# A change to a kernel

A Trainium2 kernel in raw Bass. Each change is traced through the code before it is run; then its result is given, and at the end why.

## The inputs

From the reference program:

~~~python
kernel_name = 'mk_prb_d1_jaxref_r8_01c802'
~~~

The reference program's inputs, by name, type and shape:

~~~text
L0_attn_x: float32 [32, 256, 128]
L0_attn_wq: float32 [128, 1024]
L0_attn_wk: float32 [128, 256]
L0_attn_wv: float32 [128, 256]
L0_attn_wr: float32 [128, 64]
L0_attn_wo: float32 [1024, 128]
L0_ffn_Win: float32 [128, 64]
L0_ffn_bin_: float32 [64]
L0_ffn_W1: float32 [64, 16]
L0_ffn_b1: float32 [64, 16]
L0_ffn_W2: float32 [64, 16]
L0_ffn_b2: float32 [64]
L0_ffn_Wout: float32 [64, 128]
L0_ffn_bout: float32 [128]
~~~

## The kernel

This version passes the check below. Parts that the changes do not touch are left out, as marked.

~~~python
import concourse.bass as bass
from concourse import mybir
from contextlib import ExitStack
import numpy as np
B, N, E = 32, 256, 128
NH, NKV, D, ND = 16, 4, 64, 4
HP = NH // 2
NB = N // 128
F = D // 2
GH = 128 // F
NG = NH // GH
M, INNER = 64, 16
SCALE = float(D) ** -0.5
BIG = 1.0e9
EPS = 1.0e-5
ROUND = 12582912.0
TURN = 6.283185
RING = 4
PARTS = 3
HC = INNER // 2
C_ID, C_BEFORE, C_ROW, C_FREQ, C_COLS = 0, 128, 256, 768, 768 + 2 * NG * 128
def shape_constants():
    c = np.zeros((128, C_COLS), np.float32)
    row, col = np.arange(128)[:, None], np.arange(128)[None, :]
    c[:, C_ID:C_ID + 128] = row == col
    c[:, C_BEFORE:C_BEFORE + 128] = row < col
    for half in range(2):
        r = 64 * half + row % 64
        c[:, C_ROW + 128 * half:C_ROW + 128 * half + 128] = r == col
        c[:, C_ROW + 256 + 128 * half:C_ROW + 384 + 128 * half] = np.where(r < col, -BIG, 0.0)
    freq = 1.0 / 10000.0 ** (np.arange(0, D, 2, dtype=np.float64) / D)
    left = (freq / (2 * np.pi)).astype(np.float32)
    for part in range(PARTS):
        piece = (left.view(np.uint32) & np.uint32(0xFFFF0000)).view(np.float32)
        left = left - piece
        for s in range(2):
            for h in range(NH):
                at = C_FREQ + NG * 128 * s + 128 * (h // GH) + F * (h % GH)
                c[2 * NH * part + NH * s + h, at:at + F] = piece
    return c
def routed_attention_block(nc, x, wq, wk, wv, wr, wo, Win, bin_, W1, b1, W2, b2, Wout, bout, consts, out):
    fp32, bf16 = mybir.dt.float32, mybir.dt.bfloat16
    ALU, ACT, AX = mybir.AluOpType, mybir.ActivationFunctionType, mybir.AxisListType
    ctx = ExitStack()
    with ctx:
        def sb(name, shape, dt=fp32):
            return ctx.enter_context(nc.sbuf_tensor(name, shape, dt))
        def sem(name):
            return ctx.enter_context(nc.semaphore(name))
        cst = sb("cst", [128, C_FREQ])
        ident = cst[:, C_ID:C_ID + 128]
        ident_bf = sb("ident_bf", [128, 128], bf16)
        before_bf = sb("before_bf", [128, 128], bf16)
        ones_bf = sb("ones_bf", [128, 128], bf16)
        row_bf = sb("row_bf", [128, 2, 128], bf16)
        later_bf = sb("later_bf", [128, 2, 2, 128], bf16)
        freq_bf = sb("freq_bf", [PARTS * 2 * NH, 2, NG * 128], bf16)
        quarter = sb("quarter", [128, 1])
        eps = sb("eps", [128, 1])
        wq_sb = sb("wq_sb", [128, NH * D])
        wq_rot = sb("wq_rot", [128, NH * D])
        wk_two = sb("wk_two", [128, NKV, 2, D])
        wk_rot = sb("wk_rot", [128, NKV, 2, D])
        wv_sb = sb("wv_sb", [128, NKV * D])
        wr_sb = sb("wr_sb", [128, NH * ND])
        wo_sb = sb("wo_sb", [128, HP, E])
        win_two = sb("win_two", [128, 2, M])
        wout_two = sb("wout_two", [128, E])
        w2_out = sb("w2_out", [128, HC, E])
        bin_sb = sb("bin_sb", [128, 1])
        b2_sb = sb("b2_sb", [128, 1])
        w1_in = sb("w1_in", [128, INNER])
        b1_in = sb("b1_in", [128, INNER])
        w2_in = sb("w2_in", [128, INNER])
        w1_sb = sb("w1_sb", [128, HC])
        b1_sb = sb("b1_sb", [128, HC])
        w2_sb = sb("w2_sb", [128, HC])
        bout_in = sb("bout_in", [128, 1])
        bias_col = sb("bias_col", [128, 1])
        outT = sb("outT", [128, N])
        st = sb("st", [128, B * NB, 6])
        mean = sb("mean", [128, B * NB])
        rstd = sb("rstd", [128, B * NB])
        va, vb, vc = (sb(n, [128, B * NB]) for n in ("va", "vb", "vc"))
        x_ln = sb("x_ln", [128, 2, NB, E])
        x_out = sb("x_out", [128, 2, NB, E])
        xn = sb("xn", [128, NB, E])
        xnT = sb("xnT", [128, 2, N])
        lg = sb("lg", [128, NB * NH, ND])
        ge0 = sb("ge0", [128, NB * NH, 3])
        ge1 = sb("ge1", [128, NB * NH, 2])
        ge2 = sb("ge2", [128, NB * NH, 1])
        win = sb("win", [128, NB * NH, ND])
        mem = sb("mem", [128, NB * NH, ND])
        mem_bf = sb("mem_bf", [128, NB * NH, ND], bf16)
        low = sb("low", [128, NB * NH, 1])
        slot = sb("slot", [128, 2, NB * NH, ND])
        sel = sb("sel", [128, NB * NH, 2, ND])
        sv = sb("sv", [128, NB * NH, 2])
        se = sb("se", [128, NB * NH, 2])
        smax = sb("smax", [128, NB * NH, 1])
        ssum = sb("ssum", [128, NB * NH, 1])
        wslot = sb("wslot", [128, 2, NB, NH, 2])
        pos_bf = sb("pos_bf", [128, NB, 2, NH], bf16)
        posT = sb("posT", [PARTS * 2 * NH, N], bf16)
        code = sb("code", [64, 2, 2, 2 * N], bf16)
        code_pair = sb("code_pair", [128, 4, 2, 2 * N], bf16)
        whole = sb("whole", [128, 2 * N])
        cs = sb("cs", [128, 2, NG, 2, 2 * N])
        pair_cs = sb("pair_cs", [128, 2, 2, 2 * N])
        prod_q = sb("prod_q", [128, 2, 2, 2 * N])
        prod_k = sb("prod_k", [128, 2, 2 * N])
        rot = sb("rot", [128, 4, 2, 2 * N])
        k_sb = sb("k_sb", [128, 2, 2, N])
        later = sb("later", [128, 2, 512])
        merged = sb("merged", [128, 2, 3 * 512])
        neg_max = sb("neg_max", [128, 2, 8])
        total = sb("total", [128, RING, 4])
        exp0 = sb("exp0", [128, 2, 384])
        recip0 = sb("recip0", [128, 2, 2])
        coef1 = sb("coef1", [128, 2, 2])
        scaled = sb("scaled", [128, 2, 384])
        probs = sb("probs", [128, 2, 384])
        probsT = sb("probsT", [128, 4, 384])
        v_sb = sb("v_sb", [128, 2, NB, NKV * D])
        yT = sb("yT", [128, 2, HP, N])
        sT = sb("sT", [128, 2, N])
        hT = sb("hT", [128, HC, N])
        freq_in = pair_cs[0:PARTS * 2 * NH, :, :, :].rearrange("p r c i -> p (r c i)")[:, 0:2 * NG * 128]
        wk_in = prod_q[:, 0, 0, 0:NKV * D]
        spare = [yT[:, :, :, :].rearrange("p q h n -> p (q h n)"), merged[:, :, :].rearrange("p m j -> p (m j)"),
                 exp0[:, :, :].rearrange("p r j -> p (r j)")]
        def pb(name):
            return ctx.enter_context(nc.psum_tensor(name, [128, 512], fp32))
        p_sum, p_alt = (ctx.enter_context(nc.psum_tensor(name, [128, 2, 512], fp32)) for name in ("p_sum", "p_alt"))
        p_exp, p_qk, p_misc, p_pt = (pb(n) for n in ("p_exp", "p_qk", "p_misc", "p_pt"))
        score_banks = [p_sum[:, 0], p_sum[:, 1], p_alt[:, 0], p_alt[:, 1]]
        consts_in, gate_in, weights_in = sem("consts_in"), sem("gate_in"), sem("weights_in")
        x_rest_in = [sem(f"x_rest_in{q}") for q in range(3)]
        norm_step, std_ready = sem("norm_step"), sem("std_ready")
        norm_sync, weights_made, consts_made = sem("norm_sync"), sem("weights_made"), sem("consts_made")
        zeroed, stats_read = sem("zeroed"), sem("stats_read")
        ffn_step, bias_mm, bias_made = sem("ffn_step"), sem("bias_mm"), sem("bias_made")
        x_ln_in = [sem("x_ln_in0"), sem("x_ln_in1")]
        x_out_in = [sem("x_out_in0"), sem("x_out_in1")]
        stored = [sem("stored0"), sem("stored1")]
        xn_made, xnT_mm, xnT_made = sem("xn_made"), sem("xnT_mm"), sem("xnT_made")
        logits_mm, logits_made, sT_made = sem("logits_mm"), sem("logits_made"), sem("sT_made")
        route_step, mem_made, slot_made, slot_exp = sem("route_step"), sem("mem_made"), sem("slot_made"), sem("slot_exp")
        diff_made, wslot_made = sem("diff_made"), sem("wslot_made")
        pos_mm, pos_sel, pos_made = sem("pos_mm"), sem("pos_sel"), sem("pos_made")
        code_mm, code_made = sem("code_mm"), sem("code_made")
        posT_mm, posT_made = sem("posT_mm"), sem("posT_made")
        v_mm, v_made = sem("v_mm"), sem("v_made")
# ... lines 155 to 157 left out
        rot_made = sem("rot_made")
        code_in = [sem(f"code_in{r}") for r in range(4)]
        pair_cs_in = [sem("pair_cs_in0"), sem("pair_cs_in1")]
        scores_mm, later_kept, scores_merged, max_made = sem("scores_mm"), sem("later_kept"), sem("scores_merged"), sem("max_made")
# ... lines 162 to 164 left out
        y_mm, yT_made = sem("y_mm"), sem("yT_made")
        relu_made = sem("relu_made")
        pe_waited, dve_waited, pool_waited = sem("pe_waited"), sem("dve_waited"), sem("pool_waited")
        out_mm, outT_made, out_tr, out_read = sem("out_mm"), sem("outT_made"), sem("out_tr"), sem("out_read")
        GATE_LOADS = 1 + 2 * 2
        WEIGHT_LOADS = 6 + 4 * 2
        SPARE_SEQS = (16, 12, B - 2 - 16 - 12)
        x_tok = x.rearrange("b (n p) e -> p b n e", p=128)
        out_tok = out.rearrange("b (n p) e -> p b n e", p=128)
        def wait(eng, s, value):
            if not (isinstance(value, int) and value <= 0):
                eng.wait_ge(s, value)
        def first(b):
            return isinstance(b, int) and b == 0
        def loads_of(b, par):
            return b * 8 + (16 - 8 * par)
        def body(eng, steps, prologue):
            prologue()
            steps(0, 0, True, True)
            with eng.Fori(0, (B - 4) // 2) as i:
                steps(i * 2 + 1, 1, True, True)
                steps(i * 2 + 2, 0, True, True)
            steps(B - 3, 1, True, True)
            steps(B - 2, 0, True, False)
            steps(B - 1, 1, False, False)
        def placed(b, hp):
            return code_in[hp % 4], 32 * (b * 2 + hp // 4 + 1)
        block = ctx.enter_context(nc.Block())
        @block.sync
        def _(sp):
            def load_ln(nb, par):
                wait(sp, xn_made, nb - 1)
                sp.dma_start(x_ln[:, par], x_tok[:, bass.ds(nb, 1)]).then_inc(x_ln_in[par], 16)
            def store(b, par):
                sp.wait_ge(out_read, b + 1)
                sp.dma_start(out_tok[:, bass.ds(b, 1)], x_out[:, par]).then_inc(stored[par], 16)
            def load_out(b, par):
                if not (isinstance(b, int) and b <= 1):
                    sp.wait_ge(stored[par], loads_of(b - 2, par))
                sp.dma_start(x_out[:, par], x_tok[:, bass.ds(b, 1)]).then_inc(x_out_in[par], 16)
            def place(b, hp, par):
                H, r = b * HP + hp, hp % 4
                wait(sp, scores_mm, 3 * H - 9)
                if hp == 0:
                    sp.wait_ge(code_made, 2 * b + 2)
                for h in range(2):
                    head = 2 * hp + h
                    sp.dma_start(code_pair[64 * h:64 * h + ND, r], code[ND * head:ND * head + ND, par]).then_inc(code_in[r], 16)
            def replicate(b, hp, par):
                H, r = b * HP + hp, hp % 2
                wait(sp, q_prod, H - 1)
                wait(sp, k_prod, H - 1)
                if hp == 0:
                    sp.wait_ge(first_table_made, 2 * b + 2)
                if hp == GH // 2:
                    sp.wait_ge(table_made, 2 * b + 2)
                for h in range(2):
                    rows = cs[64 * (hp % 2) + F * h:64 * (hp % 2) + F * h + F, par, hp // 2]
                    for half in range(2):
                        to = 64 * h + F * half
                        sp.dma_start(pair_cs[to:to + F, r], rows).then_inc(pair_cs_in[r], 16)
            def prologue():
                sp.dma_start(cst[:, :], consts[:, 0:C_FREQ]).then_inc(consts_in, 16)
                sp.dma_start(freq_in, consts[0:PARTS * 2 * NH, C_FREQ:C_COLS]).then_inc(consts_in, 16)
                load_ln(0, 0)
                load_ln(1, 1)
                col = lambda v: v.rearrange("(m o) -> m o", o=1)
                halves = (slice(0, 64), slice(64, 128))
                sp.dma_start(wr_sb[:, :], wr).then_inc(gate_in, 16)
                for half, rows in enumerate(halves):
                    sp.dma_start(win_two[:, half, :], Win).then_inc(gate_in, 16)
                    sp.dma_start(bin_sb[rows, :], col(bin_)).then_inc(gate_in, 16)
                sp.dma_start(wk_in, wk).then_inc(weights_in, 16)
                sp.dma_start(wq_sb[:, :], wq).then_inc(weights_in, 16)
                sp.dma_start(wv_sb[:, :], wv).then_inc(weights_in, 16)
                for rows in halves:
                    for dst, src in ((w1_in, W1), (b1_in, b1), (w2_in, W2), (wout_two, Wout)):
                        sp.dma_start(dst[rows, :], src).then_inc(weights_in, 16)
                sp.dma_start(bout_in[:, :], col(bout)).then_inc(weights_in, 16)
                sp.dma_start(b2_sb[0:64, :], col(b2)).then_inc(weights_in, 16)
                sp.dma_start(wo_sb[:, :, :], wo.rearrange("(h p) e -> p h e", p=128)).then_inc(weights_in, 16)
                at = 2
                for room, seqs, landed in zip(spare, SPARE_SEQS, x_rest_in):
                    sp.dma_start(room[:, 0:seqs * N].rearrange("p (t n e) -> p t n e", t=seqs, n=NB), x_tok[:, at:at + seqs]).then_inc(landed, 16)
                    at += seqs
                sp.dma_start(x_out[:, 0], x_tok[:, 0:1]).then_inc(x_out_in[0], 16)
                sp.wait_ge(zeroed, 1)
                replicate(0, 0, 0)
                replicate(0, 1, 0)
                place(0, 0, 0)
                replicate(0, 2, 0)
                place(0, 1, 0)
            def steps(b, par, more, more2):
                if more2:
                    load_ln(b + 2, par)
                place(b, 3, par)
                replicate(b, 3, par)
                replicate(b, 4, par)
                place(b, 2, par)
                replicate(b, 5, par)
                place(b, 4, par)
                replicate(b, 6, par)
                place(b, 5, par)
                replicate(b, 7, par)
                if more:
                    place(b + 1, 0, 1 - par)
                    replicate(b + 1, 0, 1 - par)
                place(b, 7, par)
                place(b, 6, par)
                if more:
                    place(b + 1, 1, 1 - par)
                    replicate(b + 1, 1, 1 - par)
                    replicate(b + 1, 2, 1 - par)
                if not first(b):
                    store(b - 1, 1 - par)
                if more:
                    load_out(b + 1, 1 - par)
            body(sp, steps, prologue)
            sp.wait_ge(out_read, B)
            sp.dma_start(out_tok[:, B - 1:B], x_out[:, (B - 1) % 2]).then_inc(stored[(B - 1) % 2], 16)
            sp.wait_ge(stored[0], 16 * (B // 2))
            sp.wait_ge(stored[1], 16 * (B // 2))
        @block.tensor
        def _(pe):
            mm = nc.tensor.matmul
            def transpose_x(nb, par):
                pe.wait_ge(xn_made, nb + 1)
                wait(pe, out_read, nb - 2)
                if isinstance(nb, int) and 1 <= nb <= 2:
                    pe.wait_ge(v_made, nb)
                for blk in range(NB):
                    last = nc.tensor.transpose(p_misc[:, 128 * blk:128 * blk + 128], xn[:, blk, :], ident)
                last.then_inc(xnT_mm, 1)
            def logits(nb, par):
                pe.wait_ge(xnT_made, nb + 1)
                for blk in range(NB):
                    mm(p_misc[:, 64 * blk:64 * blk + 64], xnT[:, par, 128 * blk:128 * blk + 128], wr_sb[:, :],
                       start=True, stop=True)
                mm(p_misc[:, 128:384], win_two[:, :, :].rearrange("p a m -> p (a m)"), xnT[:, par],
                   start=True, stop=True).then_inc(logits_mm, 1)
            def values(nb, par):
                pe.wait_ge(frac_made, NG * (nb + 1))
                for blk in range(NB):
                    last = mm(p_misc[:, 256 * blk:256 * blk + 256], xnT[:, par, 128 * blk:128 * blk + 128],
                              wv_sb[:, :], start=True, stop=True)
                last.then_inc(v_mm, 1)
            def positions(nb, par):
                pe.wait_ge(mem_made, nb + 1)
                pe.wait_ge(logits_made, nb + 1)
                pe.wait_ge(sT_made, nb + 1)
                m = mem_bf[:, :, :].rearrange("p (n h) d -> p n (h d)", n=NB)
                mm(p_misc[:, 0:64], before_bf[:, :], m[:, 0], start=True, stop=True)
                mm(p_misc[:, 64:128], ones_bf[:, :], m[:, 0], start=True, stop=False)
                mm(p_misc[:, 64:128], before_bf[:, :], m[:, 1], start=False, stop=True).then_inc(pos_mm, 1)
            def codes(nb, par):
                pe.wait_ge(slot_made, nb + 1)
                pe.wait_ge(pos_sel, nb + 1)
                pe.sem_inc(pe_waited, 1)
                for s in range(2):
                    for blk in range(NB):
                        at = 256 * s + 128 * blk
                        last = nc.tensor.transpose(p_misc[0:64, at:at + 128], slot[:, s, NH * blk:NH * blk + NH, :].rearrange("p h d -> p (h d)"), ident)
                last.then_inc(code_mm, 1)
            def transpose_positions(nb):
                pe.wait_ge(pos_made, nb + 1)
                pe.wait_ge(code_made, 2 * nb + 2)
                for part in range(PARTS):
                    for blk in range(NB):
                        last = mm(p_misc[2 * NH * part:2 * NH * part + 2 * NH, 128 * blk:128 * blk + 128],
                                  pos_bf[:, blk].rearrange("p s h -> p (s h)"), ident_bf[:, :], start=True, stop=True)
                last.then_inc(posT_mm, 1)
            def turn(nb, t, to=p_misc):
                if t == 0:
                    pe.wait_ge(posT_made, nb + 1)
                if to is p_misc:
                    wait(pe, frac_made, NG * nb + t)
                for s in range(2):
                    last = mm(to[:, 256 * s:256 * s + 256], freq_bf[:, s, 128 * t:128 * t + 128], posT[:, :], start=True, stop=True)
                last.then_inc(turn_mm, 1)
            def project_q(b, hp, par):
                H = b * HP + hp
                pe.wait_ge(xnT_made, b + 1)
                if hp % 2 == 0:
                    pe.wait_ge(k_kept, b * NKV + hp // 2 + 1)
                else:
                    pe.wait_ge(q_prod, H)
                mm(p_qk[:, 0:256], wq_sb[:, 128 * hp:128 * hp + 128], xnT[:, par], start=True, stop=True)
                mm(p_qk[:, 256:512], wq_rot[:, 128 * hp:128 * hp + 128], xnT[:, par], start=True, stop=True).then_inc(q_mm, 1)
            def project_k(b, kv, par):
                pe.wait_ge(xnT_made, b + 1)
                wait(pe, q_prod, b * HP + 2 * kv)
                mm(p_qk[:, 0:256], wk_two[:, kv].rearrange("p a d -> p (a d)"), xnT[:, par], start=True, stop=True)
                mm(p_qk[:, 256:512], wk_rot[:, kv].rearrange("p a d -> p (a d)"), xnT[:, par],
                   start=True, stop=True).then_inc(k_mm, 1)
            def scores(b, hp, part):
                H, r = b * HP + hp, hp % 4
                if part == 0:
                    landed, value = placed(b, hp)
                    pe.wait_ge(landed, value)
                    pe.wait_ge(rot_made, 2 * H + 2)
                wait(pe, scores_merged, 3 * H + part - 1)
                bank = (p_sum, p_alt)[(hp + part) % 2]
                for s in (part,) if part < 2 else (0, 1):
                    for factor in (code_pair, rot):
                        for h in range(2):
                            rows = slice(64 * h, 64 * h + 64)
                            if part < 2:
                                to, q, key = bank[:, h, :], factor[rows, r, 0, 256 * s + 128:256 * s + 256], factor[rows, r, 1, :]
                            else:
                                to = bank[:, h, :].rearrange("p (t s j) -> p t s j", t=2, s=2)[:, :, s]
                                q = factor[rows, r, 0, 256 * s:256 * s + 128]
                                key = factor[rows, r, 1, :].rearrange("p (t j) -> p t j", t=2)[:, :, 0:128]
                            mm(to, q, key, start=(factor is code_pair), stop=False)
                    for half in range(2):
                        for h in range(2):
# ... lines 380 to 386 left out
            def transpose_probs(b, g, mixed):
                G = b * NH + g
                pe.wait_ge(probs_made, G + 1)
                wait(pe, pt_made, G)
                wait(pe, yT_made, b * HP + mixed)
                for j in range(3):
                    last = nc.tensor.transpose(p_pt[:, 128 * j:128 * j + 128], probs[:, g % 2, 128 * j:128 * j + 128], ident)
                last.then_inc(pt_mm, 1)
            def mix_values(b, hp, par, turned):
                H, vs = b * HP + hp, slice(D * (hp // 2), D * (hp // 2) + D)
                pe.wait_ge(pt_made, b * NH + turned)
                pe.wait_ge(v_made, b + 1)
                wait(pe, yT_made, H)
                for blk, at, cols in ((0, slice(0, 256), slice(0, 256)), (1, slice(128, 256), slice(256, 384))):
                    for h in range(2):
                        last = mm(p_pt[64 * h:64 * h + 64, at], v_sb[:, par, blk, vs], probsT[:, (2 * hp + h) % 4, cols],
                                  start=(blk == 0), stop=(blk == 1))
                last.then_inc(y_mm, 1)
            def project_out(b, par, part, more):
# ... lines 406 to 412 left out
                for n in range(*((0, 5), (5, 10), (10, HC + HP))[part]):
                    features, weights = (hT[:, n, :], w2_out[:, n, :]) if n < HC else (yT[:, par, n - HC, :], wo_sb[:, n - HC, :])
                    last = mm(p_misc[:, 0:256], weights, features, start=(n == 0), stop=(n == HC + HP - 1))
                if part == 2:
                    last.then_inc(out_mm, 1)
            def transpose_out(b):
                pe.wait_ge(outT_made, b + 1)
                for blk in range(NB):
                    last = nc.tensor.transpose(p_misc[:, 256 + 128 * blk:384 + 128 * blk], outT[:, 128 * blk:128 * blk + 128], ident)
                last.then_inc(out_tr, 1)
            def prologue():
                pe.wait_ge(consts_in, 32)
                transpose_x(0, 0)
                pe.wait_ge(gate_in, 16 * GATE_LOADS)
                logits(0, 0)
                pe.wait_ge(consts_made, 7)
                positions(0, 0)
                codes(0, 0)
                transpose_positions(0)
                for t in range(NG):
                    turn(0, t, score_banks[t])
                pe.wait_ge(weights_in, 16 * WEIGHT_LOADS)
                values(0, 0)
                mm(p_pt[:, 0:1], wout_two[0:64, :], b2_sb[0:64, :], start=True, stop=True).then_inc(bias_mm, 1)
                pe.wait_ge(weights_made, 6)
                project_k(0, 0, 0)
                project_q(0, 0, 0)
                project_q(0, 1, 0)
                project_k(0, 1, 0)
                transpose_x(1, 1)
                logits(1, 1)
                pe.wait_ge(bias_made, 1)
# ... lines 445 to 544 left out
            def finish(b, par):
                mix_values(b - 1, 4, 1 - par, 10)
                scores(b - 1, 7, 2)
                transpose_probs(b - 1, 10, 5)
                transpose_probs(b - 1, 11, 5)
                mix_values(b - 1, 5, 1 - par, 12)
                transpose_probs(b - 1, 12, 6)
                transpose_probs(b - 1, 13, 6)
                mix_values(b - 1, 6, 1 - par, 14)
                transpose_probs(b - 1, 14, 7)
                transpose_probs(b - 1, 15, 7)
                mix_values(b - 1, 7, 1 - par, 16)
            body(pe, steps, prologue)
            finish(B, 0)
            for part in range(3):
                project_out(B - 1, (B - 1) % 2, part, False)
            transpose_out(B - 1)
        @block.scalar
        def _(act):
            fn = nc.scalar.activation
            def keep_xT(nb, par):
                act.wait_ge(xnT_mm, nb + 1)
                wait(act, q_mm, HP * (nb - 1))
                fn(xnT[:, par], p_misc[:, 0:256], ACT.Copy).then_inc(xnT_made, 1)
            def root(tiles, turn):
                act.wait_ge(norm_sync, turn)
                fn(vc[:, tiles], vb[:, tiles], ACT.Sqrt, bias=eps[:, 0:1]).then_inc(std_ready, 1)
            def keep_logits(nb, par):
                act.wait_ge(logits_mm, nb + 1)
                wait(act, wslot_made, nb)
                fn(lg[:, :, :].rearrange("p a d -> p (a d)"), p_misc[:, 0:128], ACT.Copy).then_inc(logits_made, 1)
                wait(act, relu_made, HC * (nb - 1))
                fn(sT[:, par], p_misc[:, 128:384], ACT.Identity, bias=bin_sb[:, 0:1]).then_inc(sT_made, 1)
            def keep_values(nb, par):
                act.wait_ge(v_mm, nb + 1)
                wait(act, y_mm, HP * (nb - 1))
                fn(v_sb[:, par].rearrange("p n d -> p (n d)"), p_misc[:, :], ACT.Copy).then_inc(v_made, 1)
            def slot_exps(nb):
                act.wait_ge(diff_made, nb + 1)
                wait(act, wslot_made, nb)
                fn(se[:, :, :], sv[:, :, :], ACT.Exp).then_inc(slot_exp, 1)
            def keep_codes(nb, par):
                act.wait_ge(code_mm, nb + 1)
                for r in range(4):
                    wait(act, code_in[r], 64 * (nb - 1))
                fn(code[:, par, 0, :], p_misc[0:64, :], ACT.Copy, scale=-1.0, bias=1.0).then_inc(code_made, 1)
                fn(code[:, par, 1, :], p_misc[0:64, :], ACT.Copy, scale=-BIG).then_inc(code_made, 1)
            def keep_positions(nb):
                act.wait_ge(posT_mm, nb + 1)
                wait(act, turn_mm, NG * nb)
                fn(posT[:, :], p_misc[0:PARTS * 2 * NH, 0:256], ACT.Copy).then_inc(posT_made, 1)
            def keep_whole(nb, t, angle=p_misc):
                act.wait_ge(turn_mm, NG * nb + t + 1)
                wait(act, frac_made, NG * nb + t)
                fn(whole[:, :], angle[:, :], ACT.Copy, bias=ROUND).then_inc(whole_made, 1)
            def absolutes(nb, par, t):
                act.wait_ge(frac_made, NG * nb + t + 1)
                fn(cs[:, par, t, 0, :], cs[:, par, t, 1, :], ACT.Abs).then_inc(abs_made, 1)
            def trig(nb, par):
                act.wait_ge(abs_made, NG * (nb + 1))
                for groups, done in ((slice(0, 1), first_table_made), (slice(1, NG), table_made)):
                    cos, sin = cs[:, par, groups, 0, :], cs[:, par, groups, 1, :]
                    fn(cos, cos, ACT.Sin, bias=quarter[:, 0:1], scale=-TURN).then_inc(done, 1)
                    fn(sin, sin, ACT.Sin, scale=-TURN).then_inc(done, 1)
            def relu(b, par, c):
                if c == 0:
                    act.wait_ge(sT_made, b + 1)
                    wait(act, out_mm, b)
                fn(hT[:, c], sT[:, par], ACT.Relu, bias=b1_sb[:, c:c + 1], scale=w1_sb[:, c:c + 1]).then_inc(relu_made, 1)
            def keep_later(b, hp, part):
                C = 3 * (b * HP + hp) + part
                act.wait_ge(scores_mm, C + 1)
                wait(act, scores_merged, C - 1)
                fn(later[:, (hp + part) % 2].rearrange("p (h j) -> p h j", h=2), (p_sum, p_alt)[(hp + part) % 2][:, :, 256:512], ACT.Copy).then_inc(later_kept, 1)
            def exps(b, g, s):
                G, r, h = b * NH + g, g % RING, g % 2
                H, m = b * HP + g // 2, (g // 2) % 2
                act.wait_ge(max_made, 2 * H + 2)
                if s == 0:
                    wait(act, scaled_made, 2 * (G - 1))
                    wait(act, coef1_step, 2 * (G - RING) + 1)
                    to = exp0[:, g % 2]
                else:
                    wait(act, probs_made, G)
                    to = p_exp[:, 0:384]
                near, far = 1024 + 256 * h + 128 * s, 512 * s + 256 * h
                fn(to[:, 128:384], merged[:, m, far:far + 256], ACT.Exp,
                   bias=neg_max[:, m, 2 * s + h:2 * s + h + 1], accum_out=total[:, r, 2 + s:3 + s])
                fn(to[:, 0:128], merged[:, m, near:near + 128], ACT.Exp,
                   bias=neg_max[:, m, 4 + 2 * h + s:5 + 2 * h + s], accum_out=total[:, r, s:s + 1]).then_inc((exp0_made, exp1_made)[s], 1)
            def keep_probsT(b, g):
                G = b * NH + g
                act.wait_ge(pt_mm, G + 1)
                wait(act, y_mm, b * HP + g // 2 - 1)
                fn(probsT[:, g % 4], p_pt[:, 0:384], ACT.Copy).then_inc(pt_made, 1)
            def keep_k(b, kv):
                act.wait_ge(k_mm, b * NKV + kv + 1)
                wait(act, k_prod, b * HP + 2 * kv - 2)
                fn(k_sb[:, kv % 2].rearrange("p c n -> p (c n)"), p_qk[:, :], ACT.Copy).then_inc(k_kept, 1)
            def keep_yT(b, hp, par):
                act.wait_ge(y_mm, b * HP + hp + 1)
                if hp == 0:
                    wait(act, out_mm, b - 1)
                fn(yT[:, par, hp], p_pt[:, 0:256], ACT.Copy).then_inc(yT_made, 1)
            def keep_outT(b):
                act.wait_ge(out_mm, b + 1)
                wait(act, out_tr, b)
                fn(outT[:, :], p_misc[:, 0:256], ACT.Identity, bias=bias_col[:, 0:1]).then_inc(outT_made, 1)
            def prologue():
                root(slice(0, 2 * NB), 1)
                keep_xT(0, 0)
                keep_logits(0, 0)
                slot_exps(0)
                keep_codes(0, 0)
                keep_positions(0)
                for t in range(NG):
                    keep_whole(0, t, score_banks[t])
                    absolutes(0, 0, t)
                keep_values(0, 0)
                trig(0, 0)
                root(slice(2 * NB, B * NB), 2)
                keep_k(0, 0)
                keep_k(0, 1)
                keep_xT(1, 1)
                keep_logits(1, 1)
                act.wait_ge(ffn_step, 2)
# ... lines 671 to 799 left out
            def finish(b, par):
                keep_probsT(b - 1, 12)
                keep_probsT(b - 1, 13)
                exps(b - 1, 14, 1)
                exps(b - 1, 15, 0)
                keep_yT(b - 1, 6, 1 - par)
                exps(b - 1, 15, 1)
                keep_probsT(b - 1, 14)
                keep_probsT(b - 1, 15)
                keep_yT(b - 1, 7, 1 - par)
# ... lines 810 to 813 left out
        def _(dve):
            tt, ts, stt = nc.vector.tensor_tensor, nc.vector.tensor_scalar, nc.vector.scalar_tensor_tensor
            lgv = lg[:, :, :]
            ORDER = (0, 1, 2, 3, 4, 5, 6, 7, 8, 14, 15, 9, 10, 11, 12, 13)
            def norm(nb, par):
                dve.wait_ge(x_ln_in[par], loads_of(nb, par))
                wait(dve, xnT_mm, nb)
                for blk in range(NB):
                    t = nb * NB + blk
                    last = ts(xn[:, blk, :], x_ln[:, par, blk, :], mean[:, bass.ds(t, 1)], rstd[:, bass.ds(t, 1)],
                              ALU.subtract, ALU.mult)
                last.then_inc(xn_made, 1)
            def route(nb, par, stage):
# ... lines 827 to 838 left out
                else:
                    dve.wait_ge(route_step, 12 * nb + (stage if stage <= 10 else stage - 1))
                l = lambda a, b_: lgv[:, :, a:b_]
                if stage == 0:
                    kept = p_misc[:, 0:128].rearrange("p (a d) -> p a d", d=ND)
                    tt(ge0[:, :, :], kept[:, :, 0:1].broadcast_to([128, NB * NH, 3]), l(1, 4), ALU.is_ge)
                    tt(ge1[:, :, :], kept[:, :, 1:2].broadcast_to([128, NB * NH, 2]), l(2, 4), ALU.is_ge)
                    tt(ge2[:, :, :], kept[:, :, 2:3], l(3, 4), ALU.is_ge).then_inc(route_step, 1)
                elif stage == 1:
# ... lines 848 to 855 left out
                elif stage == 3:
                    for n, (op, bound) in enumerate(((ALU.is_ge, 2.0), (ALU.is_ge, 1.0), (ALU.is_le, 0.0), (ALU.is_le, 1.0))):
                        last = ts(mem[:, :, n:n + 1], win[:, :, n:n + 1], bound, None, op)
                    last.then_inc(route_step, 1)
# ... lines 860 to 875 left out
                elif stage == 10:
                    tt(sv[:, :, :], sv[:, :, :], smax[:, :, :].broadcast_to([128, NB * NH, 2]), ALU.subtract).then_inc(diff_made, 1)
                elif stage == 11:
                    nc.vector.tensor_reduce(ssum[:, :, 0], se[:, :, :], AX.X, ALU.add).then_inc(route_step, 1)
                elif stage == 12:
                    nc.vector.reciprocal(ssum[:, :, :], ssum[:, :, :]).then_inc(route_step, 1)
                elif stage == 13:
                    w = wslot[:, par].rearrange("p n h s -> p (n h) s")
                    tt(w, se[:, :, :], ssum[:, :, :].broadcast_to([128, NB * NH, 2]), ALU.mult).then_inc(wslot_made, 1)
                elif stage == 14:
                    pos = p_misc[:, 0:128].rearrange("p (a d) -> p a d", d=ND)
                    tt(sel[:, :, 0, :], pos, slot[:, 0], ALU.mult)
                    tt(sel[:, :, 1, :], pos, slot[:, 1], ALU.mult).then_inc(pos_sel, 1)
                elif stage == 15:
                    with nc.allow_low_precision(reason="positions are integers below 256, exact in bf16"):
# ... lines 891 to 893 left out
                        last.then_inc(pos_made, 1)
            def fractions(nb, par, t, angle=p_misc):
                if t == 0:
                    wait(dve, k_prod, HP * (nb - 1))
                    wait(dve, q_prod, HP * (nb - 1))
                dve.wait_ge(whole_made, NG * nb + t + 1)
                stt(cs[:, par, t, 1, :], whole[:, :], -ROUND, angle[:, :], ALU.add, ALU.subtract).then_inc(frac_made, 1)
            def multiply_q(b, hp):
                H = b * HP + hp
                dve.wait_ge(pair_cs_in[hp % 2], 64 * (b * (HP // 2) + hp // 2 + 1))
                dve.wait_ge(q_mm, H + 1)
                wait(dve, rot_made, 2 * H - 3)
                tt(prod_q[:, hp % 2].rearrange("p c (s i) -> p c s i", s=2),
                   p_qk[:, :].rearrange("p (c o i) -> p c o i", c=2, o=1).broadcast_to([128, 2, 2, N]),
                   pair_cs[:, hp % 2].rearrange("p c (s i) -> p c s i", s=2), ALU.mult).then_inc(q_prod, 1)
            def merge(b, hp, part):
                C, m = 3 * (b * HP + hp) + part, hp % 2
                dve.wait_ge(later_kept, C + 1)
                if part == 0:
                    wait(dve, exp1_made, 2 * (b * HP + hp) - 2)
                both = lambda t: t.rearrange("p (h j) -> p h j", h=2)
                tt(both(merged[:, m, 512 * part:512 * part + 512]), (p_sum, p_alt)[(hp + part) % 2][:, :, 0:256], both(later[:, (hp + part) % 2]),
                   ALU.max).then_inc(scores_merged, 1)
            def largest(b, hp, far):
                H, m = b * HP + hp, hp % 2
                dve.wait_ge(scores_merged, 3 * H + (2 if far else 3))
                cols, to = (slice(0, 1024), slice(0, 4)) if far else (slice(1024, 1536), slice(4, 8))
                nc.vector.tensor_reduce(neg_max[:, m, to], merged[:, m, cols].rearrange("p (a j) -> p a j", a=4),
                                        AX.X, ALU.max, negate=True).then_inc(max_made, 1)
            def invert0(b, g):
                G = b * NH + g
                dve.wait_ge(exp0_made, G + 1)
                wait(dve, scaled_made, 2 * G - 2)
                nc.vector.reciprocal(recip0[:, g % 2], total[:, g % RING].rearrange("p (n s) -> p s n", s=2)[:, 0]).then_inc(recip0_made, 1)
            def invert1(b, g):
                G = b * NH + g
                dve.wait_ge(exp1_made, G + 1)
                nc.vector.reciprocal(p_exp[:, 384:386], total[:, g % RING].rearrange("p (n s) -> p s n", s=2)[:, 1]).then_inc(coef1_step, 1)
            def weigh1(b, g, par):
                dve.wait_ge(coef1_step, 2 * (b * NH + g) + 1)
                tt(coef1[:, g % 2], p_exp[:, 384:386], wslot[:, par, :, g, 1], ALU.mult).then_inc(coef1_step, 1)
            def combine(b, g):
                G, r = b * NH + g, g % 2
                dve.wait_ge(coef1_step, 2 * G + 2)
                dve.wait_ge(scaled_made, 2 * G + 2)
                wait(dve, pt_mm, G - 1)
                dve.sem_inc(dve_waited, 1)
                stt(probs[:, r, 0:128], p_exp[:, 0:128], coef1[:, r, 0:1], scaled[:, r, 0:128], ALU.mult, ALU.add)
                stt(probs[:, r, 128:384], p_exp[:, 128:384], coef1[:, r, 1:2], scaled[:, r, 128:384], ALU.mult, ALU.add).then_inc(probs_made, 1)
            def add_residual(b, par):
                dve.wait_ge(out_tr, b + 1)
                dve.wait_ge(x_out_in[par], loads_of(b, par))
                tt(x_out[:, par], p_misc[:, 256:512].rearrange("p (n e) -> p n e", n=NB), x_out[:, par], ALU.add).then_inc(out_read, 1)
            def rest_stats(lo, hi):
                for tile in range(lo, hi):
                    room = 0
                    at = tile
                    while at >= SPARE_SEQS[room] * NB:
                        at -= SPARE_SEQS[room] * NB
                        room += 1
                    if at == 0:
                        dve.wait_ge(x_rest_in[room], 16)
                    nc.vector.bn_stats(st[:, 2 * NB + tile, :], spare[room][:, 128 * at:128 * at + 128]).then_inc(stats_read, 1)
            steps_done = [0]
            def moments(tiles, turn):
                def step(ins):
                    steps_done[0] += 1
                    ins.then_inc(norm_step, 1)
                    dve.wait_ge(norm_step, steps_done[0])
# ... lines 963 to 979 left out
            def prologue():
                nc.vector.memset(quarter[:, :], float(np.pi / 2))
                nc.vector.memset(eps[:, :], EPS)
                nc.vector.memset(slot[:, :, :, :], 0.0)
                for par in range(2):
                    dve.wait_ge(x_ln_in[par], 16)
                    for blk in range(NB):
                        nc.vector.bn_stats(st[:, NB * par + blk, :], x_ln[:, par, blk, :]).then_inc(stats_read, 1)
                dve.wait_ge(stats_read, 2 * NB)
                moments(slice(0, 2 * NB), 1)
                norm(0, 0)
                dve.wait_ge(consts_in, 32)
                nc.vector.tensor_copy(ident_bf[:, :], ident).then_inc(consts_made, 1)
                nc.vector.tensor_copy(before_bf[:, :], cst[:, C_BEFORE:C_BEFORE + 128]).then_inc(consts_made, 1)
                nc.vector.tensor_copy(freq_bf[:, :, :].rearrange("p s f -> p (s f)"), freq_in).then_inc(consts_made, 1)
                nc.vector.memset(ones_bf[:, :], 1.0).then_inc(consts_made, 1)
                nc.vector.tensor_copy(row_bf[:, :, :].rearrange("p a i -> p (a i)"), cst[:, C_ROW:C_ROW + 256]).then_inc(consts_made, 1)
                for t in range(2):
                    nc.vector.tensor_copy(later_bf[:, :, t], cst[:, C_ROW + 256:C_ROW + 512].rearrange("p (a j) -> p a j", a=2)).then_inc(consts_made, 1)
                for stage in ORDER:
                    route(0, 0, stage)
                for t in range(NG):
                    fractions(0, 0, t, score_banks[t])
                    rest_stats(8 * t, 8 * t + 6)
                dve.wait_ge(weights_in, 16 * WEIGHT_LOADS)
                for half in range(2):
                    rows = slice(64 * half, 64 * half + 64)
                    for dst, src in ((w1_sb, w1_in), (b1_sb, b1_in), (w2_sb, w2_in)):
                        last = nc.vector.tensor_copy(dst[rows, :], src[rows, :].rearrange("p (c h) -> p c h", h=2)[:, :, half])
                last.then_inc(ffn_step, 1)
                dve.wait_ge(ffn_step, 1)
                for c in range(HC):
                    last = ts(w2_out[:, c, :], wout_two[:, :], w2_sb[:, c:c + 1], None, ALU.mult)
                last.then_inc(ffn_step, 1)
                for t in range(NG):
                    rest_stats(8 * t + 6, 8 * t + 8)
                rest_stats(8 * NG, (B - 2) * NB)
                dve.wait_ge(ffn_step, 2)
                dve.wait_ge(bias_mm, 1)
                tt(bias_col[:, :], p_pt[:, 0:1], bout_in[:, :], ALU.add).then_inc(bias_made, 1)
                dve.wait_ge(stats_read, B * NB)
                moments(slice(2 * NB, B * NB), 2)
                multiply_q(0, 0)
                multiply_q(0, 1)
                norm(1, 1)
                for stage in (0, 1, 2):
                    route(1, 1, stage)
# ... lines 1027 to 1189 left out
                    route(b + 2, par, 2)
                merge(b, 7, 2)
                largest(b, 7, 0)
            def finish(b, par):
                invert1(b - 1, 13)
                weigh1(b - 1, 13, 1 - par)
                invert0(b - 1, 14)
                combine(b - 1, 13)
                invert1(b - 1, 14)
                weigh1(b - 1, 14, 1 - par)
                combine(b - 1, 14)
                invert0(b - 1, 15)
                invert1(b - 1, 15)
                weigh1(b - 1, 15, 1 - par)
                combine(b - 1, 15)
            body(dve, steps, prologue)
            finish(B, 0)
            add_residual(B - 1, (B - 1) % 2)
        @block.gpsimd
        def _(pool):
            tt, ts = nc.gpsimd.tensor_tensor, nc.gpsimd.tensor_scalar
            def multiply_k(b, hp):
                H, kv = b * HP + hp, hp // 2
                pool.wait_ge(k_kept, b * NKV + kv + 1)
                pool.wait_ge(pair_cs_in[hp % 2], 64 * (b * (HP // 2) + hp // 2 + 1))
                wait(pool, rot_made, 2 * H)
                tt(prod_k[:, :, :].rearrange("p c (s i) -> p c s i", s=2),
                   k_sb[:, kv % 2].rearrange("p c (o i) -> p c o i", o=1).broadcast_to([128, 2, 2, N]),
                   pair_cs[:, hp % 2].rearrange("p c (s i) -> p c s i", s=2), ALU.mult).then_inc(k_prod, 1)
            def add_rotated(b, hp, what):
                H, r = b * HP + hp, hp % 2
                wait(pool, scores_mm, 3 * H - 9)
                pool.wait_ge((q_prod, k_prod)[what], H + 1)
                parts = (prod_q[:, r], prod_k)[what]
                tt(rot[:, hp % 4, what], parts[:, 0], parts[:, 1], ALU.add).then_inc(rot_made, 1)
            def scale(b, g, par):
                G, r = b * NH + g, g % 2
                pool.wait_ge(recip0_made, G + 1)
                wait(pool, probs_made, G - 1)
                pool.sem_inc(pool_waited, 1)
                for n, cols in ((0, slice(0, 128)), (1, slice(128, 384))):
                    ts(scaled[:, r, cols], exp0[:, r, cols], recip0[:, r, n:n + 1], wslot[:, par, n, g, 0:1], ALU.mult, ALU.mult).then_inc(scaled_made, 1)
            def prologue():
                nc.gpsimd.memset(code_pair[:, :, :, :], 0.0).then_inc(zeroed, 1)
                pool.wait_ge(weights_in, 16 * WEIGHT_LOADS)
                halves = lambda t: t.rearrange("p (h c f) -> p h c f", c=2, f=F)
                q_from, q_to = halves(wq_sb[:, :]), halves(wq_rot[:, :])
                ts(q_to[:, :, 0], q_from[:, :, 1], -SCALE, None, ALU.mult).then_inc(weights_made, 1)
                ts(q_to[:, :, 1], q_from[:, :, 0], SCALE, None, ALU.mult).then_inc(weights_made, 1)
                k_from = halves(wk_in)
                both = lambda v: v.rearrange("p h (o f) -> p h o f", o=1).broadcast_to([128, NKV, 2, v.shape[-1]])
                nc.gpsimd.tensor_copy(wk_two[:, :, :, :], both(wk_in.rearrange("p (h d) -> p h d", h=NKV))).then_inc(weights_made, 1)
                ts(wk_rot[:, :, :, 0:F], both(k_from[:, :, 1]), -1.0, None, ALU.mult).then_inc(weights_made, 1)
                nc.gpsimd.tensor_copy(wk_rot[:, :, :, F:D], both(k_from[:, :, 0])).then_inc(weights_made, 1)
                pool.wait_ge(weights_made, 5)
                ts(wq_sb[:, :], wq_sb[:, :], SCALE, None, ALU.mult).then_inc(weights_made, 1)
                for hp in range(2):
                    multiply_k(0, hp)
                    add_rotated(0, hp, 0)
                    add_rotated(0, hp, 1)
            def steps(b, par, more, more2):
                if not first(b):
                    scale(b - 1, 12, 1 - par)
                    scale(b - 1, 13, 1 - par)
                    scale(b - 1, 14, 1 - par)
                multiply_k(b, 2)
                if not first(b):
                    scale(b - 1, 15, 1 - par)
                add_rotated(b, 2, 0)
                add_rotated(b, 2, 1)
                scale(b, 0, par)
                add_rotated(b, 3, 0)
                scale(b, 1, par)
                multiply_k(b, 3)
                add_rotated(b, 3, 1)
                scale(b, 2, par)
                scale(b, 3, par)
                add_rotated(b, 4, 0)
                multiply_k(b, 4)
                add_rotated(b, 4, 1)
                scale(b, 4, par)
                add_rotated(b, 5, 0)
                scale(b, 5, par)
                multiply_k(b, 5)
                add_rotated(b, 5, 1)
                scale(b, 6, par)
                add_rotated(b, 6, 0)
                multiply_k(b, 6)
                add_rotated(b, 6, 1)
                scale(b, 7, par)
                add_rotated(b, 7, 0)
                multiply_k(b, 7)
                scale(b, 8, par)
                add_rotated(b, 7, 1)
                scale(b, 9, par)
                if more:
                    multiply_k(b + 1, 0)
                scale(b, 10, par)
                if more:
                    add_rotated(b + 1, 0, 0)
                    add_rotated(b + 1, 0, 1)
                scale(b, 11, par)
                if more:
                    multiply_k(b + 1, 1)
                    add_rotated(b + 1, 1, 0)
                    add_rotated(b + 1, 1, 1)
            def finish(b, par):
                scale(b - 1, 12, 1 - par)
                scale(b - 1, 13, 1 - par)
                scale(b - 1, 14, 1 - par)
                scale(b - 1, 15, 1 - par)
            body(pool, steps, prologue)
            finish(B, 0)
_INS = ["L0_attn_x", "L0_attn_wq", "L0_attn_wk", "L0_attn_wv", "L0_attn_wr", "L0_attn_wo", "L0_ffn_Win", "L0_ffn_bin_",
        "L0_ffn_W1", "L0_ffn_b1", "L0_ffn_W2", "L0_ffn_b2", "L0_ffn_Wout", "L0_ffn_bout"]
def kernel(**inputs):
# ... lines 1306 to 1311 left out
    for name in _INS:
        a = _np.ascontiguousarray(inputs[name])
        arrays[f"in_{name}_dram"] = a
        args.append(nc.dram_tensor(f"in_{name}_dram", a.shape, _mybir.dt.from_np(a.dtype), kind="ExternalInput").ap())
    arrays["shape_constants"] = shape_constants()
    args.append(nc.dram_tensor("shape_constants", (128, C_COLS), _mybir.dt.float32, kind="ExternalInput").ap())
    args.append(nc.dram_tensor("out_0_dram", (B, N, E), _mybir.dt.float32, kind="ExternalOutput").ap())
# ... lines 1319 to 1322 left out
~~~

## The check

Each version is built for the chip and then run in the instruction-level simulator with its race detector on. The run must end, and the outputs must be finite and agree with the reference within bounds. A version can fail by a data race, a semaphore race, a deadlock, NaN or inf, wrong values, a read of memory that it has not written, or a refusal by the build. The simulator fills memory that was never written with NaN and refuses most reads of bytes that still belong to an earlier tile.

## Change 1, to the kernel above

~~~diff
--- before.py
+++ after.py
@@ -12,6 +12,7 @@
 M, INNER = 64, 16
 SCALE = float(D) ** -0.5
 BIG = 1.0e9
+CODE = 32768.0
 EPS = 1.0e-5
 ROUND = 12582912.0
 TURN = 6.283185
@@ -103,7 +104,7 @@
         wslot = sb("wslot", [128, 2, NB, NH, 2])
         pos_bf = sb("pos_bf", [128, NB, 2, NH], bf16)
         posT = sb("posT", [PARTS * 2 * NH, N], bf16)
-        code = sb("code", [64, 2, 2, 2 * N], bf16)
+        code = sb("code", [64, 2, 2 * N], bf16)
         code_pair = sb("code_pair", [128, 4, 2, 2 * N], bf16)
         whole = sb("whole", [128, 2 * N])
         cs = sb("cs", [128, 2, NG, 2, 2 * N])
@@ -206,10 +207,11 @@
                 H, r = b * HP + hp, hp % 4
                 wait(sp, scores_mm, 3 * H - 9)
                 if hp == 0:
-                    sp.wait_ge(code_made, 2 * b + 2)
+                    sp.wait_ge(code_made, b + 1)
+                both = lambda t: t.rearrange("p (o j) -> p o j", o=1).broadcast_to([ND, 2, 2 * N])
                 for h in range(2):
                     head = 2 * hp + h
-                    sp.dma_start(code_pair[64 * h:64 * h + ND, r], code[ND * head:ND * head + ND, par]).then_inc(code_in[r], 16)
+                    sp.dma_start(code_pair[64 * h:64 * h + ND, r], both(code[ND * head:ND * head + ND, par])).then_inc(code_in[r], 16)
             def replicate(b, hp, par):
                 H, r = b * HP + hp, hp % 2
                 wait(sp, q_prod, H - 1)
@@ -248,7 +250,7 @@
                     sp.dma_start(room[:, 0:seqs * N].rearrange("p (t n e) -> p t n e", t=seqs, n=NB), x_tok[:, at:at + seqs]).then_inc(landed, 16)
                     at += seqs
                 sp.dma_start(x_out[:, 0], x_tok[:, 0:1]).then_inc(x_out_in[0], 16)
-                sp.wait_ge(zeroed, 1)
+                sp.wait_ge(zeroed, 5)
                 replicate(0, 0, 0)
                 replicate(0, 1, 0)
                 place(0, 0, 0)
@@ -327,7 +329,7 @@
                 last.then_inc(code_mm, 1)
             def transpose_positions(nb):
                 pe.wait_ge(pos_made, nb + 1)
-                pe.wait_ge(code_made, 2 * nb + 2)
+                pe.wait_ge(code_made, nb + 1)
                 for part in range(PARTS):
                     for blk in range(NB):
                         last = mm(p_misc[2 * NH * part:2 * NH * part + 2 * NH, 128 * blk:128 * blk + 128],
@@ -587,8 +589,7 @@
                 act.wait_ge(code_mm, nb + 1)
                 for r in range(4):
                     wait(act, code_in[r], 64 * (nb - 1))
-                fn(code[:, par, 0, :], p_misc[0:64, :], ACT.Copy, scale=-1.0, bias=1.0).then_inc(code_made, 1)
-                fn(code[:, par, 1, :], p_misc[0:64, :], ACT.Copy, scale=-BIG).then_inc(code_made, 1)
+                fn(code[:, par], p_misc[0:64, :], ACT.Copy, scale=CODE).then_inc(code_made, 1)
             def keep_positions(nb):
                 act.wait_ge(posT_mm, nb + 1)
                 wait(act, turn_mm, NG * nb)
@@ -1231,6 +1232,10 @@
                     ts(scaled[:, r, cols], exp0[:, r, cols], recip0[:, r, n:n + 1], wslot[:, par, n, g, 0:1], ALU.mult, ALU.mult).then_inc(scaled_made, 1)
             def prologue():
                 nc.gpsimd.memset(code_pair[:, :, :, :], 0.0).then_inc(zeroed, 1)
+                for n, (row, side, value) in enumerate(((32, 0, CODE), (96, 0, CODE), (32, 1, -CODE), (96, 1, -CODE))):
+                    pool.wait_ge(zeroed, n + 1)
+                    nc.gpsimd.memset(code_pair[row:row + 1, :, side, :], value).then_inc(zeroed, 1)
+                pool.wait_ge(zeroed, 5)
                 pool.wait_ge(weights_in, 16 * WEIGHT_LOADS)
                 halves = lambda t: t.rearrange("p (h c f) -> p h c f", c=2, f=F)
                 q_from, q_to = halves(wq_sb[:, :]), halves(wq_rot[:, :])
~~~

### Trace

**Step 1. The hunks.**
- `CODE = 32768.0` is a new module constant.
- `code` shrinks from `[64, 2, 2, 2 * N]` to `[64, 2, 2 * N]` bf16 in SBUF.
- `place`: the wait becomes `code_made >= b + 1`. The source becomes a broadcast view of `code`, the destination `code_pair[64h:64h+4, r]` stays, and so does semaphore `code_in[r]`.
- The sync prologue waits for `zeroed` at 5 instead of 1.
- `transpose_positions`: the wait becomes `code_made >= nb + 1`, guarding `p_misc`.
- `keep_codes`: one activation with one increment replaces two.
- The Pool prologue gains four memsets of rows 32 and 96 of `code_pair`, each with a wait and an increment on `zeroed`.

**Step 2. Does every access to `code` fit its new shape?** The writer is `fn(code[:, par], p_misc[0:64, :], ACT.Copy, scale=CODE)`, [64, 512] on both sides. The reader takes `code[ND * head:ND * head + ND, par]`. Head 0 gives rows 0 to 3 and head 15 rows 60 to 63, each [4, 512]. `both` views that as [4, 1, 512] and broadcasts it to [4, 2, 512]. The destination `code_pair[64h:64h+4, r]` is [4, 2, 512] bf16. Element counts and dtypes agree, so no cast is asked of a sync-queue DMA.

**Step 3. Is a zero-step source legal in a DMA?** The Trainium skill's DMA page warns of a destination that names an element twice, and says that a source may repeat. Here only the source repeats. Partitions come from dim 0 on both sides, and the innermost run is 512 contiguous elements. The slowest dim is 4 on both sides, so fewer than 16 engines carry data, yet the semaphore still reaches its full 16 only after the data has landed. The view is legal.

**Step 4. Counts on `code_made`.** There is one increment per batch. After `keep_codes(0, 0)` the value is 1, and `place(0, 0, 0)` waits for 1. For batch 1 both waits ask for 2, for batch 17 they ask for 18, and for batch 31 they ask for 32, the total over 32 batches. Among printed lines `code_made` is waited on only in `place` and `transpose_positions`, and both were altered. Parts of `steps` and `route` are left out; nothing printed shows another waiter.

Could the one increment fire before the read of `p_misc` ends? It is attached to the activation, so it fires on completion. That instruction reads all of `p_misc[0:64]`, and `transpose_positions` overwrites the bank only afterwards.

**Step 5. Reuse of `code[:, par]`.** `keep_codes(nb)` overwrites what batch nb - 2 used. Its wait is `code_in[r] >= 64 * (nb - 1)`. Each `place` adds 32, and each r gets two places per batch, so 64 per batch. For nb = 2 it needs 64, all of batch 0's places on that r. For nb = 31 it needs 1920 = 30 × 64, batches 0 to 29. A DMA that reads `code` twice per row still reports only at its end. The slot is free by then.

**Step 6. Pool memsets.** The first memset zeroes all 128 partitions and raises `zeroed` to 1. Trip n = 0 waits for 1, writes row 32 side 0 and raises it to 2. Then row 96 side 0 makes 3, row 32 side 1 makes 4 and row 96 side 1 makes 5. Rows 32 and 96 belong to Q7 cores 2 and 6. Each core also zeroed its own row, and the explicit wait orders the write after write in any case. The operand `code_pair[row:row+1, :, side, :]` is one partition, 4 runs of 512, in SBUF, with starts at 32 and 96. It does not touch PSUM. The value 32768 is a power of two, exact in bf16.

Can a wait on `zeroed` be met by some other increment? All five increments come from Pool, each after the previous one has been waited for. The sync engine waits for the final total. No such mix-up exists, and no memset depends on another engine, so no cycle forms.

**Step 7. Is the constant row there whenever PE reads it?** `scores` reads rows 0:64 or 64:128 of `code_pair`, after `pe.wait_ge(landed, value)`. The DMAs that raise `code_in` are issued after `sp.wait_ge(zeroed, 5)`. So memsets, sync wait, DMA, PE wait form a chain. Later DMAs write rows 0 to 3 and 64 to 67 only. Rows 32 and 96 are never overwritten, and all four r and all 512 columns hold them. Reuse of slot r keeps its wait `3 * H - 9`: at H = 4 that is 3, all three parts of H = 0; at H = 255 it is 756, all parts through H = 251.

**Step 8. Does the arithmetic give the same mask?** Before, the sum over d was (1 - q[d]) · (-BIG · k[d]): 0 for equal one-hot codes and -1e9 otherwise. Now side 0 holds CODE·q[d] plus a row of CODE, and side 1 holds CODE·k[d] plus a row of -CODE. Equal blocks give 2^30 - 2^30 = 0, unequal ones 0 - 2^30. All terms are powers of two, exact in fp32 in any order.

The code matmul comes first with `start=(factor is code_pair)`, so its sum is complete before `rot` is added. No score bits are lost to a large intermediate value.

**Step 9. What if a slot vector were all zero?** The old key would then give 0, the new one -2^30, so the forms differ. The membership lines give `win` bounds 2.0, 1.0, 0.0 and 1.0 over four blocks with pairwise comparisons. Those pick exactly two of four for every token if `win` is formed as its bounds suggest, and ties are decided by the one-sided `is_ge`. Each of the two slots then holds one 1. The stage that writes `slot` is left out; the old `1 - slot` form and the product `pos * slot` both presuppose a one-hot code. A wrong value would need a non-one-hot slot, which no printed line suggests.

**Step 10. Masked scores downstream.** A masked key is near -1.07e9, or about -2.07e9 with the later mask too. Both are finite in fp32. The row maximum comes from an unmasked key, since the token itself is never masked, so `Exp` gives 0 for masked ones as before. Neither inf nor NaN arises.

**Step 11. Neighbours and names.** Pool's next work waits for `weights_in`; it is merely later. The sync prologue is held a little longer before its first `replicate`, and those DMAs depend on nothing that waits for them to be early. `both` in `place` is a local lambda, and `CODE` clashes with no printed name. `code` shrinks, so space is no concern.

**Step 12. Weighing.** No fault was met. The riskiest new access is PE's read of rows 32 and 96 of `code_pair`, closed by `sp.wait_ge(zeroed, 5)` ahead of every placing DMA. The remaining doubt is the left-out slot stage and the builder's treatment of the broadcast source. The forecast is that the version passes.

Verdict before the run: it passes the check (chance of passing: 88 in 100).

### Result

The version passed the check.

## Why change 1 passed

A near version failed with a data race:

~~~text
RaceCondition: Serialization hazard (Pool instruction with Q7 core 0 writing SBUF partitions 32-47 then Pool instruction with Q7 core 2 writing SBUF partitions 32-47): the earlier instruction is Pool instruction #7 and engine Pool is only synchronized with Pool instructions through #5 when the current instruction issues; two Q7 cores both reading, or both writing, the same 16 SBUF partitions at the same time can corrupt data and hang the Pool engine (seen on trn2 hardware). Make the Pool engine wait for the earlier instruction's completion before it issues the current one.
Earlier instruction:
[cut]
~~~

From that version to this one:

~~~diff
--- before.py
+++ after.py
@@ -1233,8 +1233,8 @@
             def prologue():
                 nc.gpsimd.memset(code_pair[:, :, :, :], 0.0).then_inc(zeroed, 1)
-                pool.wait_ge(zeroed, 1)
-                for row in (32, 96):
-                    for side, value in ((0, CODE), (1, -CODE)):
-                        nc.gpsimd.memset(code_pair[row:row + 1, :, side, :], value).then_inc(zeroed, 1)
+                for n, (row, side, value) in enumerate(((32, 0, CODE), (96, 0, CODE), (32, 1, -CODE), (96, 1, -CODE))):
+                    pool.wait_ge(zeroed, n + 1)
+                    nc.gpsimd.memset(code_pair[row:row + 1, :, side, :], value).then_inc(zeroed, 1)
+                pool.wait_ge(zeroed, 5)
                 pool.wait_ge(weights_in, 16 * WEIGHT_LOADS)
                 halves = lambda t: t.rearrange("p (h c f) -> p h c f", c=2, f=F)
~~~

The riskiest place is the run of Pool memsets on `code_pair`. Q7 cores are counted from an operand's start partition. So the full memset writes partitions 32-47 with core 2, while a memset of `code_pair[32:33]` starts at 32 and uses core 0 on the same 16 partitions; row 96 likewise sets core 0 against core 6. Pool program order does not order the cores, so a completion wait is needed between the full memset and the row memsets, and between the row memsets and the next full-height Pool instruction. The row memsets all run on core 0, so this hazard asks for no wait between one row memset and the next.

The passing version has `pool.wait_ge(zeroed, n + 1)` before every small memset and `pool.wait_ge(zeroed, 5)` before the work that follows. `zeroed` gets one increment per memset, so each wait covers all earlier ones.

The near version waited only once, `pool.wait_ge(zeroed, 1)`, and had no wait on `zeroed` after the row memsets. Its message names a core 0 write of partitions 32-47 followed by a core 2 write of them, with Pool synchronized only through #5 against #7. That order fits a row-32 memset followed by a later full-height Pool instruction. The second is likely one of the weight preparations after `weights_in`; the message is cut before naming it. In the passing version both row-32 memsets are already covered by the loop's last wait, for `zeroed` at 4; `pool.wait_ge(zeroed, 5)` adds the last memset, row 96 side 1, against the full-height work that follows. For readers elsewhere, `sp.wait_ge(zeroed, 5)` holds back the placing DMAs.

On a chip. No chip run of this version is shown, and a pass in the simulator leaves that open.

The trace in hindsight. The forecast was right. Step 6 looked at the right place but used a wrong map, and it passed over the deciding line, the `pool.wait_ge(zeroed, 5)` after the loop. The near version already had the wait after the full memset, and the further per-trip waits separate memsets that all run on core 0 and need no wait between them, though the last of these waits also covers both row-32 memsets against the later full-height work. "Rows 32 and 96 belong to Q7 cores 2 and 6" is false for the row memsets: counted from their start partition, each runs on core 0. "Each core also zeroed its own row" gives no safety with it: cores 2 and 6 zeroed those rows, but core 0 rewrites them, so the wait after the full memset is required and not merely extra.

Step 11, "Pool's next work waits for `weights_in`; it is merely later", is false as a full account: `weights_in` orders no Pool memset, and the row memsets are closed against that work by `pool.wait_ge(zeroed, 5)`. Step 12 is wrong to call PE's read of rows 32 and 96 the riskiest new access: the fault of the near version lay between Pool writes.

Step 9 rested on the left-out slot stage, and step 4 partly on left-out lines; the run settles the one-hot doubt for the tested inputs and the builder's acceptance of the broadcast source.

To carry over. When Pool instructions with different start partitions write the same 16 partitions, count the Q7 cores from each operand's start and look for a completion wait between them, including between the last small write and the next full-height Pool instruction.
